# A change to a kernel

A Trainium2 kernel in raw Bass. Each change is traced through the code before it is run; then its result is given, and at the end why.

## The inputs

The reference program's inputs, by name, type and shape:

~~~text
L0_attn_hidden_states: float32 [8, 256, 256]
L0_attn_Wi: float32 [256, 256]
L0_attn_Wf: float32 [256, 256]
L0_attn_Wg: float32 [256, 256]
L0_attn_g_norm_weight: float32 [256]
L0_attn_Wo: float32 [256, 256]
L0_ffn_gate_w: float32 [8, 256]
L0_ffn_router_bias: float32 [8]
L0_ffn_W1: float32 [8, 256, 176]
L0_ffn_W3: float32 [8, 256, 176]
L0_ffn_W2: float32 [8, 176, 256]
L0_ffn_sw1: float32 [352, 256]
L0_ffn_sw3: float32 [352, 256]
L0_ffn_sw2: float32 [256, 352]
L1_attn_Wq: float32 [256, 256]
L1_attn_bq: float32 [256]
L1_attn_Wk: float32 [256, 256]
L1_attn_bk: float32 [256]
L1_attn_Wv: float32 [256, 256]
L1_attn_bv: float32 [256]
L1_attn_Wo: float32 [256, 256]
L1_attn_bo: float32 [256]
L1_ffn_gate_w: float32 [256, 16]
L1_ffn_expert_bias: float32 [16]
L1_ffn_shared_gate_w: float32 [256, 128]
L1_ffn_shared_up_w: float32 [256, 128]
L1_ffn_shared_down_w: float32 [128, 256]
L1_ffn_experts_gate_up: float32 [16, 256, 256]
L1_ffn_experts_down: float32 [16, 128, 256]
~~~

## The kernel

This version passes the check below. Parts that the changes do not touch are left out, as marked.

~~~python
import numpy as np
import concourse.bass as bass
from concourse import mybir
from contextlib import ExitStack
F32 = mybir.dt.float32
F16 = mybir.dt.float16
I32 = mybir.dt.int32
ALU = mybir.AluOpType
ACT = mybir.ActivationFunctionType
AX = mybir.AxisListType
P = 128
D = 256
KD = D // P
# ... lines 14 to 16 left out
T = B * S
NTT = T // P
GT = 4
NG = NTT // GT
GW = GT * P
# ... lines 22 to 24 left out
SCORE_SCALE = 0.5
# ... lines 26 to 35 left out
def macaron_kernel(nc, a, out):
    ctx = ExitStack()
    with ctx:
# ... lines 39 to 42 left out
        X = sb("X", [P, NTT, D])
        XT = sb("XT", [P, KD, T])
        XN = sb("XN", [P, NTT, D])
        ident = sb("ident", [P, P])
        ones = sb("ones", [P, P])
# ... lines 48 to 52 left out
        epsc = sb("epsc", [P, 1])
        w13_at = sb("w13", [P, KD * MOE1.E * 2 * MOE1.H])
        w2_at = sb("w2", [P, MOE1.E * D])
        LAYERS = {}
        for n, m in (("f0", MOE0), ("f1", MOE1)):
            w2 = w2_at[:, :].rearrange("p (k e d) -> p k e d", k=len(m.KH), e=m.E)
            LAYERS[n] = dict(
                m=m,
                router=sb(n + "_router", [P, KD, m.E]),
                bias=sb(n + "_bias", [P, m.E]),
                w13=w13_at[:, 0:KD * m.E * 2 * m.H].rearrange("p (k e h) -> p k e h", k=KD, e=m.E),
                w2=[w2[0:kp, k] for k, kp in enumerate(m.KH)],
                s1=sb(n + "_s1", [P, KD, m.SH]),
                s3=sb(n + "_s3", [P, KD, m.SH]),
                s2=sb(n + "_s2", [P, len(m.KS), D]),
            )
        hw = {n: sb("h_" + n, [P, KD, D]) for n in ("wf", "wi", "wg", "wo")}
        hnorm = sb("h_norm", [P, KD])
        aw = {n: sb("a_" + n, [P, KD, D]) for n in ("wq", "wk", "wv", "wo")}
        abq = sb("a_bq", [P, KD])
        abk = sb("a_bk", [P, KD])
        abv = sb("a_bv", [P, D])
        abo = sb("a_bo", [P, D])
# ... lines 76 to 79 left out
        zeros = sb("zeros", [P, D])
# ... lines 81 to 103 left out
        lgT = c(GW)
# ... lines 105 to 123 left out
        f_lo16 = [c(NTT, P, dt=F16) for _ in range(2)]
        f_hi16 = [c(NTT, 48, dt=F16) for _ in range(2)]
        f_tok16 = [c(NTT, 48, dt=F16) for _ in range(2)]
        f_ge = c(48, MAXE, parts=1)
        marks_end, c.at = c.at, shared_at
        xs = [c(D) for _ in range(R)]
        xsT = [c(KD, P) for _ in range(2)]
        sg = [c(176) for _ in range(2)]
        hh = [c(176) for _ in range(2)]
        hT = [c(2, P) for _ in range(2)]
        ys = [c(D) for _ in range(R)]
# ... lines 135 to 137 left out
        f_empty = c(48)
        f_second = c(48)
        f_rows = c(48, dt=I32)
        f_eidf = c(48, parts=1)
        f_eid = c(48, dt=I32, parts=1)
        f_sg = [c(GW) for _ in range(2)]
        f_HT = [c(3, GW) for _ in range(3)]
        c = Carve()
        g_keep = [c(GW) for _ in range(KD)]
        g_in = [c(GW) for _ in range(KD)]
        g_si = [c(GW) for _ in range(KD)]
        g_t1 = [c(GW) for _ in range(KD)]
        g_o = [c(GW) for _ in range(KD)]
# ... lines 151 to 159 stand in the diff
        vz = c(2, BT, KD * 2 * P)
        pm = [c(2, S) for _ in range(2)]
        pT = [c(2, S) for _ in range(2)]
        fT = c(2, KD, S)
        xTb = c(2, KD, S)
        mx = [c(2) for _ in range(2)]
        nm = [c(2) for _ in range(2)]
        sm = [c(2) for _ in range(2)]
        ri = [c(2) for _ in range(2)]
        bank = [ctx.enter_context(nc.psum_tensor(f"bank{i}", [P, 512], F32)) for i in range(8)]
        x_rows = nc.dram_tensor("slot_rows", (MOE1.TILES * P, D), F32, kind="Internal").ap()
        y_rows = {n: nc.dram_tensor(n + "_result_rows", (2 * T + L["m"].TILES * P, D), F32, kind="Internal").ap()
                  for n, L in LAYERS.items()}
        x_in = [sem(f"x_in{g}") for g in range(NG)]
        loads = {}
        order = [("const", [(ident, a["ident"]), (ones, a["ones"]), (ones16, a["ones16"]),
                            (before16, a["before16"]), (iota, a["iota"]),
                            (tokens16, a["tokens16"]), (spare, a["spare"])])]
        for n in ("f0", "h", "f1", "a"):
            if n in LAYERS:
                L = LAYERS[n]
                order.append((n + "_router", [(L["router"], a[n + "_router"]), (L["bias"], a[n + "_bias"])]))
# ... lines 182 to 184 left out
                for k, kp in enumerate(L["m"].KH):
# ... lines 186 to 188 left out
            elif n == "h":
                order.append(("h", [(hw[k], a["h_" + k]) for k in hw] + [(hnorm, a["h_norm"])]))
# ... lines 191 to 195 left out
        def load_now(eng, name):
            for dst, src in dict(order)[name]:
                full = dst[tuple(slice(None) for _ in dst.shape)]
                eng.dma_start(full, src).then_inc(loads[name][0], 16)
        def loaded(eng, name):
            eng.wait_ge(*loads[name])
# ... lines 202 to 218 left out
        def stage(number, kind, prev):
            totals = dict(stats=NTT, aggr=NG, stdev=NG, rstd=NG, xn=NTT, xT_psum=NTT, xT=NTT)
            mixes = kind in LAYERS
            lists = {}
            if mixes:
                m = LAYERS[kind]["m"]
                nk, tiles = len(m.KS), m.TILES
                totals |= dict(weighted1=NTT, combined1=NTT, slotted=1, rows_out=16 * 2 * NTT, rl_psum=NG, rl_copied=NG, lg_psum=NG, scored=1,
                               route=ROUTE_STEPS, both=1, pos_psum=1, marks=2, map_psum=1, rows=1, experts=1,
                               up=NG * nk, silu=NG * nk, hid=NG * nk, down=NTT, shared_added=NTT)
                totals |= {k: tiles for k in ("r_xT_psum", "r_xT", "r_up", "r_silu", "r_hid", "r_hT_psum",
                                              "r_hT", "r_down", "r_y")}
                lists = dict(row_in=(R, 16 * tiles // R), y_out=(R, 16 * tiles // R), y_in=(NG, 16 * (1 + KD)))
# ... lines 232 to 238 stand in the diff
                totals |= {k: B * HEADS for k in ("s_psum", "mx", "nm", "ri", "pT_psum", "pT")}
            got = {k: count(k, n) for k, n in totals.items()}
            got |= {k: [count(f"{k}{q}", n) for q in range(copies)] for k, (copies, n) in lists.items()}
            got |= dict(kind=kind, prev=prev, mixes=mixes, before_attention=False, x_new=count(f"x_new{number % 2}", NTT))
            return got
        stages, prev = [], None
        for number, kind in enumerate(["f0", "h", "f0", "f1", "a", "f1"]):
            if prev is not None:
                prev["before_attention"] = kind == "a"
            prev = stage(number, kind, prev)
            stages.append(prev)
        out_stored = sem("out_stored")
        def known(j):
            return isinstance(j, int)
        def after(j, n):
            return not known(j) or j >= n
# ... lines 255 to 274 left out
        def back(b, h, n):
            return (b, h - n) if h >= n else (b - 1, h - n + HEADS)
        block = ctx.enter_context(nc.Block())
        @block.sync
        def _(sp):
            x_dram = a["x"].rearrange("(g t p) d -> g p t d", g=NG, p=P)
            def load_x(g):
                sp.dma_start(X[:, g * GT:(g + 1) * GT, :], x_dram[g]).then_inc(x_in[g], 16)
# ... lines 283 to 292 left out
            sp.dma_start(x_rows.rearrange("(n p) d -> p n d", p=P),
                         zeros[:, :].unsqueeze(1).broadcast_to((P, MOE1.TILES, D))).then_inc(rows_set, 16)
# ... lines 295 to 298 left out
            for n, s in enumerate(stages):
# ... lines 300 to 304 left out
                def load_rows(j, q, r):
                    if after(j, R):
                        sp.wait_ge(*s["r_xT_psum"](j - R + 1))
                    sp.dma_start(xs[q], x_rows[bass.ds(j * P, P), :]).then_inc(s["row_in"][q].sem, 16)
# ... lines 309 to 314 left out
                for g in range(NG):
                    sp.dma_start(XN[:, g * GT:(g + 1) * GT, :], first[g]).then_inc(s["y_in"][g].sem, 16)
                    for k in range(KD):
                        sp.dma_start(XT[:, k, g * GW:(g + 1) * GW].rearrange("p (t d) -> p t d", t=GT),
# ... lines 319 to 323 left out
            for g in range(NG):
                sp.wait_ge(*last["x_new"](GT * (g + 1)))
                sp.dma_start(out_t[g], X[:, g * GT:(g + 1) * GT, :]).then_inc(out_stored, 16)
            sp.wait_ge(out_stored, 16 * NG)
        @block.gpsimd
        def _(pool):
            pool.memset(epsc[:, :], EPS).then_inc(eps_set, 1)
            pool.memset(zeros[:, :], 0.0).then_inc(zeros_set, 1)
            pool.wait_ge(rows_set, 16)
            def scatter(dst, idx, src, done):
                pool.indirect_dma_start(out=dst, out_offset=bass.IndirectOffsetOnAxis(ap=idx, axis=0),
                                        in_=src, in_offset=None).then_inc(done.sem, 16)
            def copy_sequence(s, b):
# ... lines 337 to 339 left out
                pool.tensor_copy(xTb[:, b % 2], XT[:, :, b * S:(b + 1) * S]).then_inc(s["xTb"].sem, 1)
            for n, s in enumerate(stages):
# ... lines 342 to 356 left out
                for i in range(NTT):
# ... lines 358 to 366 left out
                    pool.tensor_tensor(X[:, i, :], XN[:, i, :], X[:, i, :], ALU.add).then_inc(s["combined1"].sem, 1)
        @block.scalar
        def _(act):
            act.wait_ge(eps_set, 1)
            def weight(s, g):
                if s is None or not s["mixes"]:
                    return
                act.wait_ge(*s["y_in"][g](16 * (1 + KD)))
                for i in range(GT * g, GT * (g + 1)):
                    act.activation(XN[:, i, :], XN[:, i, :], ACT.Copy,
                                   scale=wts[:, 0, i:i + 1]).then_inc(s["weighted1"].sem, 1)
            def stdev(s, g):
                act.wait_ge(*s["aggr"](g + 1))
                act.activation(sd[:, bass.ds(g * GT, GT)], mv[:, bass.ds(g * GT, GT), 1], ACT.Sqrt,
                               bias=epsc[:, :]).then_inc(s["stdev"].sem, 1)
            def copy_xT(s, g, t, banks=2):
                act.wait_ge(*s["xT_psum"](GT * g + t + 1))
                act.activation(XT[:, :, bass.ds((GT * g + t) * P, P)],
                               bank[t % banks][:, 0:D].rearrange("p (k n) -> p k n", k=KD),
                               ACT.Copy).then_inc(s["xT"].sem, 1)
            def mixture(s):
# ... lines 388 to 390 left out
                def logits(g):
                    act.wait_ge(*s["rl_psum"](g + 1))
                    act.activation(lgT[0:m.E, :], bank[6][0:m.E, :], ACT.Copy).then_inc(s["rl_copied"].sem, 1)
# ... lines 394 to 402 left out
                stdev(s, 0)
                stdev(s, 1)
                for g in range(NG):
                    for t in range(GT):
                        copy_xT(s, g, t)
                    if g + 2 < NG:
                        stdev(s, g + 2)
                    logits(g)
                act.wait_ge(*s["lg_psum"](NG))
                act.activation(f_score[:, 0:NTT * m.E], bank[7][:, 0:NTT * m.E], ACT.Sigmoid).then_inc(s["scored"].sem, 1)
                shared_silu(0, NG * nk)
                def xT(j, q, r):
                    act.wait_ge(*s["r_xT_psum"](j + 1))
                    if after(j, 2):
                        act.wait_ge(*s["r_up"](j - 1))
                    act.activation(xsT[q % 2], bank[q % 2][:, 0:D].rearrange("p (k n) -> p k n", k=KD),
                                   ACT.Copy).then_inc(s["r_xT"].sem, 1)
                def silu(j, q, r):
                    act.wait_ge(*s["r_up"](j + 1))
                    if after(j, 2):
                        act.wait_ge(*s["r_hid"](j - 1))
                    act.activation(sg[q % 2][:, 0:m.H], bank[2 + q % 2][:, 0:m.H], ACT.Silu).then_inc(s["r_silu"].sem, 1)
                def y(j, q, r):
                    act.wait_ge(*s["r_down"](j + 1))
                    if after(j, R):
                        act.wait_ge(*s["y_out"][q](16 * r))
                    act.activation(ys[q], bank[6 + q % 2][:, 0:D], ACT.Copy).then_inc(s["r_y"].sem, 1)
                def step(j, q, r):
                    if not known(j) or j < m.TILES:
                        silu(j, q, r)
                    if not known(j) or j + 2 < m.TILES:
                        xT(j + 2, (q + 2) % R, None)
                    if after(j, 2):
                        y(j - 2, (q - 2) % R, r if q >= 2 else r - 1)
                xT(0, 0, 0)
                xT(1, 1, 0)
                rounds(act, m.TILES, step, more=2)
            def recurrence(s):
# ... lines 441 to 484 stand in the diff
                        copy_xT(s, g, t, banks=1)
                def queries(b, side):
                    act.wait_ge(*s["q_psum"](b + 1))
                    for h in range(HEADS):
                        c, p = h // 2, h % 2
                        r = slice(p * HD, (p + 1) * HD)
                        act.activation(qz[r, side, h, :], bank[1][r, c * S:(c + 1) * S], ACT.Identity,
                                       bias=abq[r, c:c + 1]).then_inc(s["q"].sem, 1)
                def keys(b, side):
                    act.wait_ge(*s["k_psum"](b + 1))
                    for c in range(KD):
                        act.activation(kT[:, side, c, :], bank[1][:, c * S:(c + 1) * S], ACT.Identity,
                                       bias=abk[:, c:c + 1]).then_inc(s["k"].sem, 1)
                def exps(b, h):
                    n = HEADS * b + h
                    act.wait_ge(*s["nm"](n + 1))
                    if after(b, 1) or h >= 2:
                        act.wait_ge(*s["pT_psum"](n - 1))
                    for q in range(BT):
                        act.activation(pm[h % 2][:, q, :], bank[2 + h % 2][:, q * S:(q + 1) * S], ACT.Exp,
                                       scale=SCORE_SCALE, bias=nm[h % 2][:, q:q + 1],
                                       accum_out=sm[h % 2][:, q:q + 1]).then_inc(s["exp"].sem, 1)
                def copy_pT(b, h):
                    n = HEADS * b + h
                    act.wait_ge(*s["pT_psum"](n + 1))
                    if after(b, 1) or h >= 2:
                        act.wait_ge(*s["f_psum"](n - 1))
                    act.activation(pT[h % 2], bank[4 + h % 2][:, :].rearrange("p (k n) -> p k n", k=2),
                                   ACT.Copy).then_inc(s["pT"].sem, 1)
                def features(b, h, side):
                    act.wait_ge(*s["f_psum"](HEADS * b + h + 1))
                    act.activation(fT[:, side, h // 2, :], bank[6][:, (h // 2) * S:(h // 2 + 1) * S],
                                   ACT.Copy).then_inc(s["fT"].sem, 1)
                def step(b, side):
                    for h in range(HEADS):
# ... lines 520 to 525 left out
                        pb, ph = back(b, h, 2)
                        if after(b, 1) or h >= 2:
                            if not known(b) or pb < B:
                                copy_pT(pb, ph)
                        pb, ph = back(b, h, 3)
                        if (after(b, 1) or h >= 3) and ph % 2 and (not known(b) or pb < B):
                            features(pb, ph, side if h >= 3 else 1 - side)
                        if known(b) and (b, h) == (0, 0):
                            stdev(s, 3)
                        if known(b) and b < 2:
                            copy_xT(s, 2 + b, h, banks=1)
                for g in range(NG):
                    weight(s["prev"], g)
                stdev(s, 0)
                stdev(s, 1)
# ... lines 541 to 544 left out
                stdev(s, 2)
# ... lines 546 to 558 left out
        def _(pe):
            loaded(pe, "const")
            def transpose_x(s, g, t, banks=2):
                i = GT * g + t
                pe.wait_ge(*s["xn"](i + 1))
                if i >= banks:
                    pe.wait_ge(*s["xT"](i - banks + 1))
                for k in range(KD):
                    last = pe.transpose(bank[t % banks][:, k * P:(k + 1) * P], XN[:, i, k * P:(k + 1) * P], ident[:, :])
                last.then_inc(s["xT_psum"].sem, 1)
            def mixture(s):
# ... lines 570 to 578 left out
                def logits(g):
                    pe.wait_ge(*s["xT"](GT * (g + 1)))
                    for k in range(KD):
                        last = pe.matmul(bank[6][0:E, :], L["router"][:, k, :], XT[:, k, g * GW:(g + 1) * GW],
                                         start=(k == 0), stop=(k == KD - 1))
                    last.then_inc(s["rl_psum"].sem, 1)
                def shared_up(first, end):
                    for n in range(first, end):
# ... lines 587 to 590 left out
                        for w, b in ((L["s1"], 2), (L["s3"], 4)):
                            for k in range(KD):
                                last = pe.matmul(bank[b + n % 2][0:kp, :], w[:, k, c * P:c * P + kp],
                                                 XT[:, k, g * GW:(g + 1) * GW], start=(k == 0), stop=(k == KD - 1))
                        last.then_inc(s["up"].sem, 1)
                def shared_down(g):
                    pe.wait_ge(*s["hid"](nk * (g + 1)))
                    for t in range(GT):
# ... lines 599 to 601 left out
                        for c, kp in enumerate(m.KS):
                            last = pe.matmul(bank[6 + i % 2][:, 0:D], f_HT[g % 3][0:kp, c, t * P:(t + 1) * P],
# ... lines 604 to 623 left out
                loaded(pe, s["kind"] + "_router")
# ... lines 625 to 631 left out
                loaded(pe, s["kind"] + "_shared")
# ... lines 633 to 641 left out
                def xT(j, q, r):
                    pe.wait_ge(*s["row_in"][q](16 * (r + 1)))
                    if after(j, 2):
# ... lines 645 to 649 left out
                def experts(j, n):
                    back = 2 if after(j, 2) else 0
                    _, held["e"] = nc.values_load_multi_w_load_instructions(
                        f_eid[0:1, bass.ds(j - back, n + back)], engines=(mybir.EngineType.PE,), min_val=0, max_val=E - 1,
                        skip_runtime_bounds_check_because="the vector engine has limited them to the experts")
                    held["first"] = j if known(j) else R - 2
                    held["back"] = back
                def expert(j, q, ago):
                    at = j - held["first"] if known(j) else (q + ago - held["first"]) % R - ago
                    return held["e"][at + held["back"]]
                def up(j, q, r):
                    e = expert(j, q, 0)
                    pe.wait_ge(*s["r_xT"](j + 1))
                    if after(j, 2):
                        pe.wait_ge(*s["r_hid"](j - 1))
                    for k in range(KD):
                        last = pe.matmul(bank[2 + q % 2][:, 0:2 * m.H], xsT[q % 2][:, k, :],
                                         L["w13"][:, k, bass.ds(e, 1), :], start=(k == 0), stop=(k == KD - 1))
                    last.then_inc(s["r_up"].sem, 1)
                def hid(j, q, r):
                    pe.wait_ge(*s["r_hid"](j + 1))
                    if after(j, 2):
                        pe.wait_ge(*s["r_hT"](j - 1))
                    for k, kp in enumerate(m.KH):
# ... lines 674 to 676 left out
                def down(j, q, r):
                    e = expert(j, q, 2)
                    pe.wait_ge(*s["r_hT"](j + 1))
                    if after(j, 2):
                        pe.wait_ge(*s["r_y"](j - 1))
                    for k, kp in enumerate(m.KH):
                        last = pe.matmul(bank[6 + q % 2][:, 0:D], hT[q % 2][0:kp, k, :],
                                         L["w2"][k][:, bass.ds(e, 1), :], start=(k == 0), stop=(k == len(m.KH) - 1))
                    last.then_inc(s["r_down"].sem, 1)
                def step(j, q, r):
                    if not known(j) or j < m.TILES:
                        up(j, q, r)
                    if not known(j) or j + 2 < m.TILES:
                        xT(j + 2, (q + 2) % R, r if q < R - 2 else r + 1)
                    if after(j, 1) and (not known(j) or j - 1 < m.TILES):
                        hid(j - 1, (q - 1) % R, None)
                    if after(j, 2):
                        down(j - 2, (q - 2) % R, None)
                loaded(pe, s["kind"] + "_experts")
                pe.wait_ge(*s["experts"](1))
                xT(0, 0, 0)
                xT(1, 1, 0)
# ... lines 699 to 750 stand in the diff
                def transpose_group(g):
                    for t in range(GT):
                        transpose_x(s, g, t, banks=1)
                def project(b, w, psum):
                    for c in range(KD):
                        for k in range(KD):
                            last = pe.matmul(bank[1][:, c * S:(c + 1) * S], aw[w][:, k, c * P:(c + 1) * P],
                                             XT[:, k, bass.ds(b * S, S)], start=(k == 0), stop=(k == KD - 1))
                    last.then_inc(psum.sem, 1)
                def queries(b):
                    pe.wait_ge(*s["xT"](BT * (b + 1)))
                    if after(b, 1):
                        pe.wait_ge(*s["k"](KD * b))
                    project(b, "wq", s["q_psum"])
                def keys(b):
                    pe.wait_ge(*s["q"](HEADS * (b + 1)))
                    project(b, "wk", s["k_psum"])
                def values(b, side):
                    pe.wait_ge(*s["xTb"](b + 1))
                    if after(b, 3):
                        pe.wait_ge(*s["x_new"](BT * (b - 2)))
                    for t in range(BT):
                        for k in range(KD):
                            last = pe.matmul(bank[7][:, t * D:(t + 1) * D], xTb[:, side, k, t * P:(t + 1) * P],
                                             aw["wv"][:, k, :], start=(k == 0), stop=(k == KD - 1))
                    last.then_inc(s["v_psum"].sem, 1)
                def scores(b, h, side):
# ... lines 778 to 780 left out
                    if after(b, 1) or h >= 2:
# ... lines 782 to 786 left out
                def transpose_weights(b, h):
                    n = HEADS * b + h
                    pe.wait_ge(*s["pm"](BT * (n + 1)))
                    if after(b, 1) or h >= 2:
# ... lines 791 to 796 left out
                def features(b, h, side):
# ... lines 798 to 801 left out
                    if h % 2 == 0 and (after(b, 1) or h):
# ... lines 803 to 807 left out
                    last.then_inc(s["f_psum"].sem, 1)
                def project_out(b, side):
# ... lines 810 to 812 left out
                    for t in range(BT):
                        for c in range(KD):
                            last = pe.matmul(bank[7][:, t * D:(t + 1) * D], fT[:, side, c, t * P:(t + 1) * P],
                                             aw["wo"][:, c, :], start=(c == 0), stop=(c == KD - 1))
                    last.then_inc(s["o_psum"].sem, 1)
                def step(b, side):
                    for h in range(HEADS):
# ... lines 820 to 829 left out
                        pb, ph = back(b, h, 2)
                        if (after(b, 1) or h >= 2) and (not known(b) or pb < B):
                            transpose_weights(pb, ph)
                        pb, ph = back(b, h, 3)
                        if (after(b, 1) or h >= 3) and (not known(b) or pb < B):
                            features(pb, ph, side if h >= 3 else 1 - side)
                        if h == 3 and after(b, 1):
                            project_out(b - 1, 1 - side)
                        if known(b) and b < 2:
                            transpose_x(s, 2 + b, h, banks=1)
# ... lines 840 to 854 left out
        def _(dve):
            def x_tile(g, t):
                return X[:, bass.ds(GT * g + t, 1), :].rearrange("p a d -> p (a d)")
            def combine(s, g):
                dve.wait_ge(*s["y_in"][g](16 * (1 + KD)))
                for i in range(GT * g, GT * (g + 1)):
                    dve.wait_ge(*s["combined1"](i + 1))
                    x = X[:, i, :].rearrange("p (k d) -> p k d", k=KD)
                    dve.scalar_tensor_tensor(x, XT[:, :, i * P:(i + 1) * P], wts[:, 1, i:i + 1], x,
                                             ALU.mult, ALU.add).then_inc(s["x_new"].sem, 1)
            def moments(s, g):
                if s["prev"] is None:
                    dve.wait_ge(x_in[g], 16)
                else:
                    if s["prev"]["mixes"]:
                        combine(s["prev"], g)
                    dve.wait_ge(*s["prev"]["x_new"](GT * (g + 1)))
                for i in range(GT * g, GT * (g + 1)):
                    dve.bn_stats(st[:, i, :], X[:, i, :]).then_inc(s["stats"].sem, 1)
                for i in range(GT * g, GT * (g + 1)):
                    dve.wait_ge(*s["stats"](i + 1))
                    last = dve.bn_aggr(mv[:, i, :], st[:, i, :])
                last.then_inc(s["aggr"].sem, 1)
            def normalise(s, g):
                span = slice(GT * g, GT * (g + 1))
                dve.wait_ge(*s["stdev"](g + 1))
                dve.reciprocal(rs[:, span], sd[:, span]).then_inc(s["rstd"].sem, 1)
                dve.wait_ge(*s["rstd"](g + 1))
                for i in range(GT * g, GT * (g + 1)):
                    dve.tensor_scalar(XN[:, i, :], X[:, i, :], mv[:, i, 0:1], rs[:, i:i + 1],
                                      ALU.subtract, ALU.mult).then_inc(s["xn"].sem, 1)
            def norm(s, g):
                moments(s, g)
                normalise(s, g)
            def mixture(s):
# ... lines 890 to 893 left out
                def chain(ins):
                    steps[0] += 1
                    ins.then_inc(s["route"].sem, 1)
# ... lines 897 to 904 left out
                def choices():
                    dve.wait_ge(*s["scored"](1))
                    loaded(dve, s["kind"] + "_router")
                    chain(dve.tensor_tensor(sel, score, L["bias"][:, :].unsqueeze(1).broadcast_to((P, NTT, E)), ALU.add))
                    number = numbers.unsqueeze(1).broadcast_to((P, NTT, E))
                    for k in range(2):
# ... lines 911 to 917 left out
                        if k == 0:
                            chain(dve.scalar_tensor_tensor(sel, oh[0], -BIG, sel, ALU.mult, ALU.add))
                    chain(dve.memset(f_m16[:, NTT * E:(NTT + 1) * E], 0.0))
                    dve.tensor_tensor(f_m16[:, 0:NTT * E].rearrange("p (t e) -> p t e", e=E), oh[0], oh[1],
                                      ALU.add).then_inc(s["both"].sem, 1)
                def weights():
                    for k in range(2):
                        chain(dve.tensor_tensor(tmp, oh[k], score, ALU.mult))
                        chain(dve.tensor_reduce(f_top[:, k, :], tmp, AX.X, ALU.add))
                    chain(dve.tensor_tensor(f_sum, f_top[:, 0, :], f_top[:, 1, :], ALU.add))
                    if s["kind"] == "f0":
                        chain(dve.tensor_scalar(f_sum, f_sum, 1e-12, None, ALU.max))
                    else:
                        chain(dve.tensor_scalar(f_sum, f_sum, 1e-20, None, ALU.add))
                    chain(dve.reciprocal(f_sum, f_sum))
                    for k in range(2):
                        chain(dve.scalar_tensor_tensor(wts[:, k, :], f_top[:, k, :], 0.5, f_sum, ALU.mult, ALU.mult))
                def places():
# ... lines 936 to 939 left out
                    chain(dve.tensor_scalar(f_cnt[:, 0:E], total, float(P - 1), None, ALU.add))
                    chain(dve.tensor_scalar(tiles_i, f_cnt[:, 0:E], 7, None, ALU.arith_shift_right))
                    chain(dve.tensor_copy(tiles_f, tiles_i))
                    chain(dve.tensor_tensor_scan(cum, ones[:, 0:E], tiles_f, 0.0, ALU.mult, ALU.add))
                    chain(dve.tensor_tensor(base, cum, tiles_f, ALU.subtract))
                    chain(dve.tensor_scalar(base, base, float(P), None, ALU.mult))
                    chain(dve.tensor_tensor(pos, p0, base.unsqueeze(1).broadcast_to((P, NTT, E)), ALU.add))
                    for k in range(2):
                        chain(dve.tensor_tensor(tmp, oh[k], pos, ALU.mult))
                        chain(dve.tensor_reduce(f_slotf[:, k, :], tmp, AX.X, ALU.add))
                    flat = "p a b -> p (a b)"
                    si, sf = slots[:, :, :].rearrange(flat), f_slotf.rearrange(flat)
                    dve.tensor_copy(si, sf).then_inc(s["slotted"].sem, 1)
                def split_slots():
                    flat = "p a b -> p (a b)"
                    si = slots[:, :, :].rearrange(flat)
                    dve.wait_ge(*s["slotted"](1))
                    chain(dve.tensor_scalar(f_hi.rearrange(flat), si, 7, None, ALU.arith_shift_right))
                    chain(dve.tensor_scalar(f_lo.rearrange(flat), si, P - 1, None, ALU.bitwise_and))
                    chain(dve.tensor_copy(f_hif.rearrange(flat), f_hi.rearrange(flat)))
                    chain(dve.tensor_copy(f_lof.rearrange(flat), f_lo.rearrange(flat)))
                def mark(k):
                    chain(dve.tensor_tensor(f_hi16[k][:, :, 0:NT], iota[:, 0:NT].unsqueeze(1).broadcast_to((P, NTT, NT)),
                                            f_hif[:, k, :].unsqueeze(2).broadcast_to((P, NTT, NT)), ALU.is_equal))
                    chain(dve.tensor_tensor(f_tok16[k][:, :, 0:NT], f_hi16[k][:, :, 0:NT],
                                            tokens16[:, :].unsqueeze(2).broadcast_to((P, NTT, NT)), ALU.mult))
# ... lines 966 to 968 left out
                def tile_experts():
# ... lines 970 to 972 left out
                    chain(dve.tensor_reduce(f_eidf[:, 0:NT], ge, AX.X, ALU.add))
                    dve.tensor_scalar(f_eid[:, 0:NT], f_eidf[:, 0:NT], float(E - 1), None, ALU.min).then_inc(s["experts"].sem, 1)
                def rows():
# ... lines 976 to 979 left out
                    chain(dve.tensor_tensor(full, both[:, 0, :], both[:, 1, :], ALU.add))
                    chain(dve.scalar_tensor_tensor(empty, full, 0.0, spare[:, 0:NT], ALU.is_equal, ALU.mult))
                    chain(dve.tensor_scalar(second, both[:, 1, :], 0.0, float(T), ALU.is_gt, ALU.mult))
                    chain(dve.scalar_tensor_tensor(full, full, -1.0, second, ALU.add, ALU.add))
                    dve.tensor_tensor(f_rows[:, 0:NT], full, empty, ALU.add).then_inc(s["rows"].sem, 1)
                def shared_hidden(first, end):
                    for n in range(first, end):
# ... lines 987 to 991 left out
                        dve.tensor_tensor(f_HT[g % 3][0:kp, c, :], f_sg[n % 2][0:kp, :], bank[4 + n % 2][0:kp, :],
                                          ALU.mult).then_inc(s["hid"].sem, 1)
                def shared_add(g):
                    for t in range(GT):
                        i = GT * g + t
                        dve.wait_ge(*s["down"](i + 1))
                        dve.scalar_tensor_tensor(X[:, i, :], bank[6 + i % 2][:, 0:D], 0.5, X[:, i, :],
                                                 ALU.mult, ALU.add).then_inc(s["shared_added"].sem, 1)
                moments(s, 0)
                moments(s, 1)
                for g in range(NG):
                    normalise(s, g)
                    if g + 2 < NG:
                        moments(s, g + 2)
# ... lines 1006 to 1025 left out
                def hid(j, q, r):
                    dve.wait_ge(*s["r_silu"](j + 1))
                    if after(j, 2):
                        dve.wait_ge(*s["r_hT_psum"](j - 1))
                    dve.tensor_tensor(hh[q % 2][:, 0:m.H], sg[q % 2][:, 0:m.H], bank[2 + q % 2][:, m.H:2 * m.H],
                                      ALU.mult).then_inc(s["r_hid"].sem, 1)
                def hidT(j, q, r):
                    dve.wait_ge(*s["r_hT_psum"](j + 1))
                    if after(j, 2):
                        dve.wait_ge(*s["r_down"](j - 1))
                    for k, kp in enumerate(m.KH):
                        last = dve.tensor_copy(hT[q % 2][0:kp, k, :], bank[4 + q % 2][0:kp, k * P:(k + 1) * P])
                    last.then_inc(s["r_hT"].sem, 1)
                def step(j, q, r):
                    if after(j, 1):
                        hidT(j - 1, (q - 1) % R, None)
# ... lines 1042 to 1066 stand in the diff
                        for b in range(GW // S):
                            seq = slice(b * S, (b + 1) * S)
                            last = dve.tensor_tensor_scan(g_o[c][:, seq], g_keep[c][:, seq], g_t1[c][:, seq], 0.0,
# ... lines 1070 to 1098 stand in the diff
                    normalise(s, g)
                    span = slice(GT * g, GT * (g + 1))
                    dve.wait_ge(*s["xn"](GT * (g + 1)))
                    dve.tensor_tensor(X[:, span, :], X[:, span, :], abo[:, :].unsqueeze(1).broadcast_to((P, GT, D)),
                                      ALU.add).then_inc(s["bo"].sem, 1)
                def values(b, side):
                    dve.wait_ge(*s["v_psum"](b + 1))
                    if after(b, 2):
                        dve.wait_ge(*s["f_psum"](HEADS * (b - 1)))
                    for p in range(2):
                        dve.tensor_tensor(
                            vz[:, side].rearrange("p t (c n) -> p t c n", c=KD)[:, :, :, p * (P + HD):p * (P + HD) + HD],
                            bank[7][:, :].rearrange("p (t c h d) -> p t c h d", t=BT, c=KD, h=2)[:, :, :, p, :],
                            abv[:, :].rearrange("p (c h d) -> p c h d", c=KD, h=2)[:, :, p, :]
                            .unsqueeze(1).broadcast_to((P, BT, KD, HD)), ALU.add).then_inc(s["v"].sem, 1)
                def maxima(b, h):
                    n = HEADS * b + h
                    dve.wait_ge(*s["s_psum"](n + 1))
                    dve.tensor_reduce(mx[h % 2], bank[2 + h % 2][:, :].rearrange("p (q n) -> p q n", q=BT),
                                      AX.X, ALU.max).then_inc(s["mx"].sem, 1)
                    dve.wait_ge(*s["mx"](n + 1))
                    if after(b, 1) or h >= 2:
                        dve.wait_ge(*s["exp"](BT * (n - 1)))
                    dve.tensor_scalar(nm[h % 2], mx[h % 2], -SCORE_SCALE, None, ALU.mult).then_inc(s["nm"].sem, 1)
                def weights(b, h):
                    n = HEADS * b + h
                    dve.wait_ge(*s["exp"](BT * (n + 1)))
                    dve.reciprocal(ri[h % 2], sm[h % 2]).then_inc(s["ri"].sem, 1)
                    dve.wait_ge(*s["ri"](n + 1))
                    for q in range(BT):
                        dve.tensor_scalar(pm[h % 2][:, q, :], pm[h % 2][:, q, :], ri[h % 2][:, q:q + 1], None,
                                          ALU.mult).then_inc(s["pm"].sem, 1)
                def add_out(b):
                    dve.wait_ge(*s["o_psum"](b + 1))
                    dve.wait_ge(*s["bo"](NG))
                    for t in range(BT):
                        x = X[:, bass.ds(BT * b + t, 1), :].rearrange("p a d -> p (a d)")
                        dve.tensor_tensor(x, bank[7][:, t * D:(t + 1) * D], x, ALU.add).then_inc(s["x_new"].sem, 1)
                def step(b, side):
                    for h in range(HEADS):
# ... lines 1139 to 1142 left out
                        pb, ph = back(b, h, 1)
                        if (after(b, 1) or h >= 1) and (not known(b) or pb < B):
                            weights(pb, ph)
                        if known(b) and (b, h) == (0, 0):
                            moments(s, 3)
                        if known(b) and (b, h) == (0, 1):
                            rest(s, 3)
                    if after(b, 1):
                        add_out(b - 1)
                moments(s, 0)
                moments(s, 1)
                rest(s, 0)
                rest(s, 1)
                moments(s, 2)
# ... lines 1157 to 1170 left out
def constants():
    k = np.arange(P)
    return {
        "ident": np.eye(P, dtype=np.float32),
        "ones": np.ones((P, P), np.float32),
        "ones16": np.ones((P, P), np.float16),
# ... lines 1177 to 1181 left out
def kernel(**inputs):
# ... lines 1183 to 1192 left out
    arrays = dict(constants())
    arrays["x"] = np.ascontiguousarray(v["L0_attn_hidden_states"].reshape(T, D))
# ... lines 1195 to 1209 left out
    for n, src in (("wf", "Wf"), ("wi", "Wi"), ("wg", "Wg"), ("wo", "Wo")):
# ... lines 1211 to 1216 left out
    arrays["a_bv"] = np.broadcast_to(v[at + "bv"], (P, D)).copy()
    arrays["a_bo"] = np.broadcast_to(v[at + "bo"], (P, D)).copy()
# ... lines 1219 to 1225 left out
~~~

## The check

Each version is built for the chip and then run in the instruction-level simulator with its race detector on. The run must end, and the outputs must be finite and agree with the reference within bounds. A version can fail by a data race, a semaphore race, a deadlock, NaN or inf, wrong values, a read of memory that it has not written, or a refusal by the build. The simulator fills memory that was never written with NaN and refuses most reads of bytes that still belong to an earlier tile. The race detector takes semaphore waits and drains, with what follows from them, as order. Queue order serves between TensorE's matmuls and transposes, except in the row-tile case below; on another engine it does not order a compute instruction's write after an earlier compute instruction's read, whatever the distance. It also counts as data races, when nothing orders them, two engines on one PSUM bank and 32-partition quadrant, reads included; two matmuls from different row tiles of one tiling mode into one bank and quadrant; and two Pool instructions in which different Q7 cores both read or both write the same 16 partitions, the cores being counted from each operand's start partition. A wait on an engine's compute instruction covers its earlier compute instructions. Most reads of SBUF or PSUM bytes last written under another tensor's name are refused, padding included.

## Change 1, to the kernel above

~~~diff
--- before.py
+++ after.py
@@ -151,9 +151,9 @@
         g_so = [c(GW) for _ in range(KD)]
         g_sq = [c(GW) for _ in range(KD)]
         g_gw = [c(GW) for _ in range(KD)]
-        g_ms = c(GT)
-        g_rms = [c(GT) for _ in range(NG)]
-        g_t = c(KD, GW)
+        g_ms = c(NTT)
+        g_rms = c(NTT)
+        g_t = c(2, KD, GW)
         c = Carve()
         qz = c(2, HEADS, S)
         kT = c(2, KD, S)
@@ -232,7 +232,7 @@
             elif kind == "h":
                 totals |= {k: KD * NG for k in ("f_psum", "i_psum", "g_psum", "keep", "in_", "si", "sq", "t1",
                                                 "t2", "scan", "gw", "so", "t3", "t")}
-                totals |= dict(ms_psum=NG, ms=NG, rms=NG, o_psum=NTT)
+                totals |= dict(ms_psum=NG, ms=NG // 2, rms=NG // 2, o_psum=NTT)
             else:
                 totals |= dict(q_psum=B, q=B * HEADS, k_psum=B, k=B * KD, xTb=B, v_psum=B, v=2 * B,
                                f_psum=B * HEADS, fT=B * KD, o_psum=B, bo=NG, exp=B * 2 * HEADS, pm=B * 2 * HEADS)
@@ -441,44 +441,48 @@
                 def first(g):
                     for c in range(KD):
                         n = KD * g + c
+                        f, i, gate = (bank[2 + (3 * n + k) % 4][:, :] for k in range(3))
                         act.wait_ge(*s["f_psum"](n + 1))
-                        if after(g, 1):
+                        if g:
                             act.wait_ge(*s["scan"](n - KD + 1))
-                        act.activation(g_keep[c], bank[2][:, :], ACT.Sigmoid).then_inc(s["keep"].sem, 1)
-                        act.activation(g_in[c], bank[2][:, :], ACT.Sigmoid, scale=-1.0).then_inc(s["in_"].sem, 1)
+                        act.activation(g_keep[c], f, ACT.Sigmoid).then_inc(s["keep"].sem, 1)
+                        act.activation(g_in[c], f, ACT.Sigmoid, scale=-1.0).then_inc(s["in_"].sem, 1)
                         act.wait_ge(*s["i_psum"](n + 1))
-                        act.activation(g_si[c], bank[3][:, :], ACT.Sigmoid).then_inc(s["si"].sem, 1)
+                        act.activation(g_si[c], i, ACT.Sigmoid).then_inc(s["si"].sem, 1)
                         act.wait_ge(*s["g_psum"](n + 1))
-                        if after(g, 1):
+                        if g:
                             act.wait_ge(*s["ms_psum"](g))
-                        act.activation(g_sq[c], bank[4][:, :], ACT.Square).then_inc(s["sq"].sem, 1)
-                def mean_square(g):
-                    act.wait_ge(*s["ms_psum"](g + 1))
-                    if g:
-                        act.wait_ge(*s["rms"](g))
-                    act.activation(g_ms, bank[5][:, 0:GT], ACT.Sqrt, scale=1.0 / D, bias=epsc[:, :]).then_inc(s["ms"].sem, 1)
+                        act.activation(g_sq[c], gate, ACT.Square).then_inc(s["sq"].sem, 1)
+                        if g:
+                            act.wait_ge(*s["t"](n - KD + 1))
+                        act.activation(g_gw[c], gate, ACT.Copy, scale=hnorm[:, c:c + 1]).then_inc(s["gw"].sem, 1)
+                def mean_squares(half):
+                    act.wait_ge(*s["ms_psum"](2 * half + 2))
+                    act.activation(g_ms[:, 2 * GT * half:2 * GT * (half + 1)], bank[1][:, 2 * GT * half:2 * GT * (half + 1)],
+                                   ACT.Sqrt, scale=1.0 / D, bias=epsc[:, :]).then_inc(s["ms"].sem, 1)
                 def second(g):
                     for c in range(KD):
                         n = KD * g + c
                         act.wait_ge(*s["scan"](n + 1))
-                        if after(g, 1):
+                        if g:
                             act.wait_ge(*s["t"](n - KD + 1))
                         act.activation(g_so[c], g_o[c], ACT.Sigmoid).then_inc(s["so"].sem, 1)
+                loaded(act, "h")
                 for g in range(NG):
                     weight(s["prev"], g)
-                stdev(s, 0)
-                stdev(s, 1)
-                for t in range(GT):
-                    copy_xT(s, 0, t)
+                for g in range(NG):
+                    stdev(s, g)
+                    if g < 2:
+                        for t in range(GT):
+                            copy_xT(s, g, t, banks=1)
                 for g in range(NG):
                     first(g)
-                    if g + 1 < NG:
+                    if g in (0, 1):
                         for t in range(GT):
-                            copy_xT(s, g + 1, t)
-                    mean_square(g)
-                    if g + 2 < NG:
-                        stdev(s, g + 2)
+                            copy_xT(s, g + 2, t, banks=1)
                     second(g)
+                    if g % 2:
+                        mean_squares(g // 2)
             def attention(s):
                 def copy_group(g):
                     for t in range(GT):
@@ -699,52 +703,49 @@
                 rounds(pe, m.TILES, step, more=2, ahead=experts)
             def recurrence(s):
                 loaded(pe, "h")
+                def transpose_group(g):
+                    for t in range(GT):
+                        transpose_x(s, g, t, banks=1)
                 def project(g):
                     pe.wait_ge(*s["xT"](GT * (g + 1)))
                     for c in range(KD):
                         n = KD * g + c
-                        for w, b, psum, used in (("wf", 2, s["f_psum"], s["in_"]), ("wi", 3, s["i_psum"], s["t1"]),
-                                                 ("wg", 4, s["g_psum"], s["gw"])):
-                            if after(g, 1) or c:
-                                pe.wait_ge(*used(n))
-                            for k in range(KD):
-                                last = pe.matmul(bank[b][:, :], hw[w][:, k, c * P:(c + 1) * P],
-                                                 XT[:, k, bass.ds(g * GW, GW)], start=(k == 0), stop=(k == KD - 1))
+                        for k, (w, psum) in enumerate((("wf", s["f_psum"]), ("wi", s["i_psum"]), ("wg", s["g_psum"]))):
+                            m = 3 * n + k
+                            if m >= 4:
+                                pe.wait_ge(*(s["in_"], s["t1"], s["gw"])[(m - 4) % 3]((m - 4) // 3 + 1))
+                            for kk in range(KD):
+                                last = pe.matmul(bank[2 + m % 4][:, :], hw[w][:, kk, c * P:(c + 1) * P],
+                                                 XT[:, kk, g * GW:(g + 1) * GW], start=(kk == 0), stop=(kk == KD - 1))
                             last.then_inc(psum.sem, 1)
                 def squares(g):
-                    if g:
-                        pe.wait_ge(*s["ms"](g))
+                    if g == 2:
+                        pe.wait_ge(*s["ms"](1))
                     pe.wait_ge(*s["sq"](KD * (g + 1)))
                     for t in range(GT):
                         for c in range(KD):
-                            last = pe.matmul(bank[5][:, t:t + 1], g_sq[c][:, t * P:(t + 1) * P], ones[:, 0:1],
+                            last = pe.matmul(bank[1][:, GT * g + t:GT * g + t + 1], g_sq[c][:, t * P:(t + 1) * P], ones[:, 0:1],
                                              start=(c == 0), stop=(c == KD - 1))
                     last.then_inc(s["ms_psum"].sem, 1)
                 def project_out(g):
                     pe.wait_ge(*s["t"](KD * (g + 1)))
                     for t in range(GT):
                         i = GT * g + t
-                        if after(g, 1) or t >= 2:
+                        if i >= 2:
                             pe.wait_ge(*s["x_new"](i - 1))
                         for c in range(KD):
-                            last = pe.matmul(bank[6 + t % 2][:, 0:D], g_t[:, c, t * P:(t + 1) * P], hw["wo"][:, c, :],
+                            last = pe.matmul(bank[6 + t % 2][:, 0:D], g_t[:, g % 2, c, t * P:(t + 1) * P], hw["wo"][:, c, :],
                                              start=(c == 0), stop=(c == KD - 1))
                         last.then_inc(s["o_psum"].sem, 1)
-                def group(g):
-                    for t in range(GT):
-                        transpose_x(s, g, t)
-                    project(g)
-                    squares(g)
-                for t in range(GT):
-                    transpose_x(s, 0, t)
+                transpose_group(0)
+                transpose_group(1)
                 for g in range(NG):
                     project(g)
+                    if g < 2:
+                        transpose_group(g + 2)
+                    squares(g)
                     if g:
                         project_out(g - 1)
-                    if g + 1 < NG:
-                        for t in range(GT):
-                            transpose_x(s, g + 1, t)
-                    squares(g)
                 project_out(NG - 1)
             def attention(s):
                 loaded(pe, "a")
@@ -1042,25 +1043,12 @@
                     if not known(j) or j < NT:
                         hid(j, q, r)
                 rounds(dve, NT, step, more=1)
-            def add_out(s, g, first_bank, scale=None):
-                for t in range(GT):
-                    dve.wait_ge(*s["o_psum"](GT * g + t + 1))
-                    psum = bank[first_bank + t % 2][:, 0:D]
-                    if scale is None:
-                        ins = dve.tensor_tensor(x_tile(g, t), psum, x_tile(g, t), ALU.add)
-                    else:
-                        ins = dve.scalar_tensor_tensor(x_tile(g, t), psum, scale[:, t:t + 1], x_tile(g, t),
-                                                       ALU.mult, ALU.add)
-                    ins.then_inc(s["x_new"].sem, 1)
             def recurrence(s):
-                loaded(dve, "h")
                 def front(g):
                     for c in range(KD):
                         n = KD * g + c
                         dve.wait_ge(*s["si"](n + 1))
-                        dve.tensor_tensor(g_t1[c], g_si[c], bank[3][:, :], ALU.mult).then_inc(s["t1"].sem, 1)
-                        dve.wait_ge(*s["sq"](n + 1))
-                        dve.tensor_scalar(g_gw[c], bank[4][:, :], hnorm[:, c:c + 1], None, ALU.mult).then_inc(s["gw"].sem, 1)
+                        dve.tensor_tensor(g_t1[c], g_si[c], bank[2 + (3 * n + 1) % 4][:, :], ALU.mult).then_inc(s["t1"].sem, 1)
                         dve.wait_ge(*s["t1"](n + 1))
                         dve.tensor_tensor(g_t1[c], g_t1[c], g_in[c], ALU.mult).then_inc(s["t2"].sem, 1)
                         dve.wait_ge(*s["t2"](n + 1))
@@ -1070,29 +1058,38 @@
                                                           ALU.mult, ALU.add)
                         last.then_inc(s["scan"].sem, 1)
                 def back(g):
-                    dve.wait_ge(*s["ms"](g + 1))
-                    dve.reciprocal(g_rms[g], g_ms).then_inc(s["rms"].sem, 1)
-                    dve.wait_ge(*s["rms"](g + 1))
                     for c in range(KD):
                         n = KD * g + c
                         dve.wait_ge(*s["so"](n + 1))
                         dve.tensor_tensor(g_so[c], g_o[c], g_so[c], ALU.mult).then_inc(s["t3"].sem, 1)
                         dve.wait_ge(*s["t3"](n + 1))
-                        if after(g, 1):
-                            dve.wait_ge(*s["o_psum"](GT * g))
-                        dve.tensor_tensor(g_t[:, c, :], g_so[c], g_gw[c], ALU.mult).then_inc(s["t"].sem, 1)
-                norm(s, 0)
-                norm(s, 1)
+                        dve.wait_ge(*s["gw"](n + 1))
+                        if g >= 2:
+                            dve.wait_ge(*s["o_psum"](GT * (g - 1)))
+                        dve.tensor_tensor(g_t[:, g % 2, c, :], g_so[c], g_gw[c], ALU.mult).then_inc(s["t"].sem, 1)
+                def scales(half):
+                    span = slice(2 * GT * half, 2 * GT * (half + 1))
+                    dve.wait_ge(*s["ms"](half + 1))
+                    dve.reciprocal(g_rms[:, span], g_ms[:, span]).then_inc(s["rms"].sem, 1)
+                    dve.wait_ge(*s["rms"](half + 1))
+                def add_out(s, g):
+                    for i in range(GT * g, GT * (g + 1)):
+                        dve.wait_ge(*s["o_psum"](i + 1))
+                        dve.scalar_tensor_tensor(X[:, i, :], bank[6 + i % 2][:, 0:D], g_rms[:, i:i + 1], X[:, i, :],
+                                                 ALU.mult, ALU.add).then_inc(s["x_new"].sem, 1)
+                moments(s, 0)
+                for g in range(NG):
+                    if g + 1 < NG:
+                        moments(s, g + 1)
+                    normalise(s, g)
                 for g in range(NG):
                     front(g)
+                    back(g)
+                    if g % 2:
+                        scales(g // 2)
                     if g:
-                        add_out(s, g - 1, 6, g_rms[g - 1])
-                    if g + 2 < NG:
-                        moments(s, g + 2)
-                    back(g)
-                    if g + 2 < NG:
-                        normalise(s, g + 2)
-                add_out(s, NG - 1, 6, g_rms[NG - 1])
+                        add_out(s, g - 1)
+                add_out(s, NG - 1)
             def attention(s):
                 loaded(dve, "a")
                 def rest(s, g):
~~~

### Trace

1. Hunks in order.
 - Carve: `g_ms`, `g_rms` become [P, NTT]; `g_t` gets two copies.
 - Totals: `ms`, `rms` become NG // 2 = 2.
 - ACT: `first` reads rotating banks 2..5 and now also makes `g_gw`; `mean_squares(half)` reads bank 1; all `stdev` come early; transposes use bank 0 only; `loaded(act, "h")` is added.
 - PE: `project` rotates banks 2 + m % 4; `squares` writes bank 1 columns GT*g+t; `project_out` reads `g_t[:, g % 2]`; the order changes.
 - DVE: `add_out` becomes local, `g_gw` leaves, `scales(half)` and a new order arrive, `loaded(dve, "h")` goes.

2. Carve space. `g_t` grows from 2·512·4 = 4096 B to 8192 B; `g_ms` 16 to 64 B; `g_rms` 64 B as before. Eight pairs of GW make 32768 B, so the h carve is 41088 B per partition. Attention, with HEADS = 4, S = 256, BT = 2, takes 8192+4096+8192+4096·4, about 36.9 KB. The mixture's carve is largely left out, and so is Carve's size. The total cannot be formed; growth is about 4 KB.

3. Do bytes newly covered by `g_t` still have users from the previous mixture? The first `g_t` write is after DVE waits `so`, hence after ACT's `weight` waited `y_in` for every group, which follows the row traffic of stage 0. PE and DVE work of stage 0 precedes `xn` in queue and wait order. The printed waits close it. After h, stage f0 starts DVE work behind `add_out(3)`, which waited `o_psum(16)`, PE's last reading of `g_t`.

4. Bank rotation, m = 3n+k. m = 0,1,2,3 go to banks 2,3,4,5; m = 4 returns to bank 2 and waits (m-4)%3 = 0, `in_`(1). The readers of m = 0 are `keep` and `in_`, both ACT, `in_` last. m = 5 waits `t1`(1); bank 3's readers are `si` on ACT and `t1` on DVE, which waited `si`. m = 6 waits `gw`(1); readers `sq`, then `gw`. Middle trip m = 11: 7%3 = 1, 7//3+1 = 3, `t1`(3), owner n = 2, k = 1. Last m = 23: 19%3 = 1, 19//3+1 = 7, `t1`(7), n = 6, k = 1. Consumers use `(3 * n + k) % 4` and `(3 * n + 1) % 4`, the same mapping. ACT and DVE share a bank only on the input gate, where `dve.wait_ge(*s["si"](n + 1))` orders them.

5. Bank 1. `squares(0)` and `squares(1)` write columns 0..7. ACT reads 0..7 after `ms_psum(2)`. `squares(2)` waits `ms(1)`, so PE does not write while ACT reads. `squares(3)` follows on the PE queue, and `mean_squares(1)` waits `ms_psum(4)`. Does a later start=True damage finished columns? The Trainium skill's PSUM page says that the first matmul clears written-bits for the whole bank, not data. Each column's two matmuls are adjacent, so no open sum is hit.

6. Who used bank 1 before and after? Before, on ACT: stage 0's `xT` copies; `squares(0)` waits `sq(2)`, a later ACT instruction. After: stage 2's transpose with t = 1 writes bank 1 behind `xn(2)`, produced by DVE after `scales(1)` waited `ms(2)`. Ordered. In h, transposes use `banks=1`, so bank 0 alone, each behind `xT(i)`.

7. Start-up order. DVE: moments 0, 1, normalise 0, moments 2, normalise 1, moments 3, normalise 2, 3. ACT: stdev 0, copies 0, stdev 1, copies 1, stdev 2, 3. normalise(0) needs `stdev(1)`, which needs `aggr(1)`. ACT copies 0 need transposes of XN 0..3, which need `xn` from normalise(0) and, past tile 0, ACT's copy of the tile before. No cycle. `normalise` overwrites XN[g] after `combine(g)` waited for `combined1`, and copy_xT overwrites XT[g] behind the same chain.

8. Main loop, g = 0. PE project(0) needs `in_(1)` and `t1(1)`; ACT first(0) c = 0 gives `si`, DVE front(0) gives `t1`. PE transposes group 2: tile 8 waits `xT(8)`, given already; tile 9 waits `xT(9)`, copied by ACT after first(0). first(0) needs only project(0), so it ends. squares(0) waits `sq(2)`. ACT second(0) waits scan 1, 2, given by front(0); back(0) waits so and `gw`, given.

9. g = 1. PE project(1) waits up to `t1(3)`; DVE is past back(0). ACT first(1) waits `ms_psum(1)` and `t(1)`, `t(2)`: given. transpose group 3 pairs with copies after first(1). squares(1) waits `sq(4)`. project_out(0): tile 2 waits `x_new(1)`, which needs scales(0), `ms(1)`, mean_squares(0), which needs second(1) and `ms_psum(2)`; squares(1) stands before project_out(0). So nothing circles.

10. g = 2 and 3. squares(2) waits `ms(1)`, given. project_out(1) tile 6 waits `x_new(5)`: DVE add_out(1) after back(2), which waits `o_psum(4)` and `so(6)`; ACT second(2) needs front(2). project(3) follows. back(3) waits `o_psum(8)`, from project_out(1). scales(1) waits `ms(2)`: second(3) needs front(3); `ms_psum(4)` comes from squares(3), ahead of project_out(2). project_out(2) tile 10 waits `x_new(9)`, after scales(1). The last, tile 15, waits `x_new(14)` in add_out(3). The loop drains.

11. Buffer reuse. `g_t` copy 0 is rewritten at g = 2 after `o_psum(4)`, all of project_out(0). `g_gw` on ACT waits `t(n - KD + 1)`, its last reader; its reader waits `gw(n+1)`. `g_sq` waits `ms_psum(g)`. `g_so` waits `t`. `g_o` rewritten by scan(g): ACT's read is covered by `so`, DVE's by the `t3` wait. `g_t1` rewritten after scan(g-1): DVE waited `so`, which followed `scan` on ACT. `g_keep`, `g_in`, `g_si` wait `scan`, whose producer had read all three.

12. Removed waits: DVE no longer reads `hnorm`; ACT does, behind `loaded(act, "h")`. The new `scale=hnorm[:, c:c + 1]` is a [P, 1] SBUF pointer on ACT, legal. The outer `add_out` has no other printed caller; attention defines its own `add_out(b)`.

13. Values. `g_rms[:, i:i + 1]` with i = GT·g+t matches bank 1 column GT·g+t. `x_new` gets 16 increments, `gw` 8, `ms` 2, `rms` 2, as totalled. Bank 6 + i%2 equals 6 + t%2 because GT = 4. All column reads of `g_ms` fall in the half just written.

14. Weighing: no fault met. The residual doubt is the unseen size of the carve (step 2). The riskiest new access is the rotating gate bank, read twice by ACT before PE refills it; `pe.wait_ge(*(s["in_"], s["t1"], s["gw"])[(m - 4) % 3]((m - 4) // 3 + 1))` closes it. The forecast is a pass.

Verdict before the run: it passes the check (chance of passing: 87 in 100).

### Result

The version passed the check.

## Why change 1 passed

A near version deadlocked:

~~~text
DeadlockException: Deadlock detected!
simulate(): machine quiescent with 33 timeline(s) still parked — deadlock:
  core 0 I-1009: parked on SemWait { wait: SyncWait { sync_type: semaphore, id: 126, ant_name: Some("slotted"), wait_mode: sem_ge_imm, wait_value: Some(2), wait_reg: None }, receive_overhead_ns: 8 }
  core 0 I-2418: parked on SemWait { wait: SyncWait { sync_type: semaphore, id: 174, ant_name: Some("f_psum"), wait_mode: sem_ge_imm, wait_value: Some(5), wait_reg: None }, receive_overhead_ns: 4 }
[cut]
~~~

From that version to this one:

~~~diff
--- before.py
+++ after.py
@@ -1044,14 +1044,4 @@
                         hid(j, q, r)
                 rounds(dve, NT, step, more=1)
-            def add_out(s, g, first_bank, scale=None):
-                for t in range(GT):
-                    dve.wait_ge(*s["o_psum"](GT * g + t + 1))
-                    psum = bank[first_bank + t % 2][:, 0:D]
-                    if scale is None:
-                        ins = dve.tensor_tensor(x_tile(g, t), psum, x_tile(g, t), ALU.add)
-                    else:
-                        ins = dve.scalar_tensor_tensor(x_tile(g, t), psum, scale[:, t:t + 1], x_tile(g, t),
-                                                       ALU.mult, ALU.add)
-                    ins.then_inc(s["x_new"].sem, 1)
             def recurrence(s):
                 def front(g):
@@ -1083,4 +1073,9 @@
                     dve.reciprocal(g_rms[:, span], g_ms[:, span]).then_inc(s["rms"].sem, 1)
                     dve.wait_ge(*s["rms"](half + 1))
+                def add_out(s, g):
+                    for i in range(GT * g, GT * (g + 1)):
+                        dve.wait_ge(*s["o_psum"](i + 1))
+                        dve.scalar_tensor_tensor(X[:, i, :], bank[6 + i % 2][:, 0:D], g_rms[:, i:i + 1], X[:, i, :],
+                                                 ALU.mult, ALU.add).then_inc(s["x_new"].sem, 1)
                 moments(s, 0)
                 for g in range(NG):
@@ -1090,11 +1085,10 @@
                 for g in range(NG):
                     front(g)
-                    if g >= 2:
-                        add_out(s, g - 2, 6, g_rms[:, GT * (g - 2):GT * (g - 1)])
                     back(g)
                     if g % 2:
                         scales(g // 2)
-                add_out(s, NG - 2, 6, g_rms[:, GT * (NG - 2):GT * (NG - 1)])
-                add_out(s, NG - 1, 6, g_rms[:, GT * (NG - 1):GT * NG])
+                    if g:
+                        add_out(s, g - 1)
+                add_out(s, NG - 1)
             def attention(s):
                 loaded(dve, "a")
~~~

The risk lies in where `add_out` stands in the DVE loop. `project_out(0)` stands in PE's g = 1 trip, ahead of `project(2)`. From its tile 2 it runs `pe.wait_ge(*s["x_new"](i - 1))`, here x_new(1), which only `add_out(0)` raises. DVE must therefore issue `add_out(0)` before it needs anything from `project(2)`. The lines `if g:` and `add_out(s, g - 1)`, after `back(1)` and `scales(0)`, do that. `scales(0)` needs ms(1), from `second(1)` and ms_psum(2), and `squares(1)` precedes `project_out(0)` on PE, so nothing circles.

The near version had `if g >= 2:` and `add_out(s, g - 2, ...)` after `front(g)`. `front(2)` waits si(5); ACT's `first(2)` waits f_psum(5); PE reaches `project(2)` only after `project_out(0)`, which waits x_new(1), which stands behind `front(2)` on DVE. I-2418, parked on `f_psum` with value 5, is likely that ACT wait, since n = 4 belongs to g = 2. The `slotted` wait for 2 is likely a later stage's wait, held up behind this one. The PE and DVE waits of the ring are in the cut part. The deciding rule comes from the code: each queue issues in order, and a wait blocks what follows it.

The trace in hindsight. The forecast was right. Step 9 decided it: project_out(0) tile 2 waits x_new(1), reached through scales(0), ms(1), second(1) and ms_psum(2), with squares(1) ahead on PE. Step 10 carried the same order to the end with x_new(5), x_new(9) and x_new(14). Step 14 named the rotating gate bank as the riskiest access; the near run shows the placement of `add_out` as an actual breaking point, already closed in steps 9 and 10. The build settles the space doubt of step 2, whose carve size rests on left-out lines. Step 3 leans on left-out row traffic of the mixture; the pass supports it in the simulator only, and a chip run was not run.

To carry over. When a software pipeline's lag between a PE producer and the DVE step that frees its banks changes, trace the free-bank wait through every queue's issue order, and check that the freeing step is issued before its own queue needs PE's next group.
